# A change to a kernel

A Trainium2 kernel in raw Bass. Each change is traced through the code before it is run; then its result is given, and at the end why.

## The inputs

From the reference program:

~~~python
kernel_name = 'mk_xattn_ffn_d2_seqx_r8_0b6d4f'
~~~

The reference program's inputs, by name, type and shape:

~~~text
x: float32 [8, 128, 128]
ctx_1024: float32 [8, 128, 128]
fside_Bx16xSxS2_0: float32 [8, 16, 128, 128]
fside_SxS2_0: float32 [128, 128]
mask_BxS2_bf0: bool [8, 128]
L0_xattn_Wq: float32 [128, 128]
L0_xattn_bq: float32 [128]
L0_xattn_Wk: float32 [128, 128]
L0_xattn_bk: float32 [128]
L0_xattn_Wv: float32 [128, 128]
L0_xattn_bv: float32 [128]
L0_xattn_Wo: float32 [128, 128]
L0_xattn_bo: float32 [128]
L0_ffn_Wg: float32 [128, 8]
L0_ffn_W1: float32 [8, 128, 256]
L0_ffn_W2: float32 [8, 256, 128]
L1_xattn_Wq: float32 [128, 128]
L1_xattn_bq: float32 [128]
L1_xattn_Wk: float32 [128, 128]
L1_xattn_bk: float32 [128]
L1_xattn_Wv: float32 [128, 128]
L1_xattn_bv: float32 [128]
L1_xattn_Wo: float32 [128, 128]
L1_xattn_bo: float32 [128]
L1_ffn_ew: float32 [6, 3]
L1_ffn_act_w: float32 [6]
L1_ffn_We: float32 [20, 128, 128]
L1_ffn_be: float32 [20, 128]
L1_ffn_Wq: float32 [6, 128, 128]
L1_ffn_Wk: float32 [6, 128, 128]
L1_ffn_Wv: float32 [6, 128, 128]
L1_ffn_Wo: float32 [6, 128, 128]
L1_ffn_ln_g: float32 [128]
L1_ffn_ln_b: float32 [128]
~~~

## The kernel

This version passes the check below. Parts that the changes do not touch are left out, as marked.

~~~python
from contextlib import ExitStack
import concourse.bass as bass
from concourse import mybir
F32 = mybir.dt.float32
U8 = mybir.dt.uint8
U32 = mybir.dt.uint32
ALU = mybir.AluOpType
ACT = mybir.ActivationFunctionType
AX_X = mybir.AxisListType.X
NB = 8
T = 128
E = 128
H0, D0 = 16, 8
G1, H1 = 8, 8
NEXP, HID = 8, 256
H3, D3 = 8, 16
NODES = 6
SCALE0 = D0 ** -0.5
SCALE1 = 2 ** -0.5
SCALE3 = D3 ** -0.5
FS = 3
VW0 = 128 + D0
VW3 = 128 + D3
class Batch:
    def __init__(self, reg, off):
        self.reg, self.off = reg, off
        self.n = off if reg is None else 2 * reg + off
        self.p = off % 2
        self.turn = off // 2 if reg is None else reg + off // 2
    def before(self, k):
        if self.reg is None and self.off - k < 0:
            return None
        return self.earlier(k)
    def earlier(self, k):
        off = self.off - k
        if self.reg is None and not 0 <= off < NB:
            return None
        return Batch(self.reg, off)
def each_batch(step, lag, ahead_of={}):
    for t in range(0, NB + lag):
        if t in ahead_of:
            ahead_of[t]()
        step(Batch(None, t))
def node_sources(c):
    nsrc = min(c + 1, 5)
    first = sum(min(k + 1, 5) for k in range(c))
    snode = c - nsrc
    return (c, snode + 1, snode + nsrc // 2 + 1), (first + nsrc - 1, first, first + nsrc // 2)
def xattn_ffn_kernel(nc, x_h, ctxT_h, fside_h, mask_h, wa_h, wb_h, wc_h, wd_h, cols_h, rows_h, out_h):
    ctx = ExitStack()
    with ctx:
        def sb(name, shape, dt=F32):
            return ctx.enter_context(nc.sbuf_tensor(name, shape, dt))
        def sem(name):
            return ctx.enter_context(nc.semaphore(name))
        x_all = sb("x_all", [T, NB, E])
        ctxT = sb("ctxT", [E, NB, T])
        mask_u32 = sb("mask_u32", [T, NB * T // 4], U32)
        mask_u8 = mask_u32[:, :].bitcast(U8).rearrange("p (b t) -> p b t", t=T)
        wa = sb("wa", [E, 5, 128])
        wb = sb("wb", [E, 8 + 2 * NEXP * HID // 128 * 128])
        wc = sb("wc", [E, 4, 128])
        wd = sb("wd", [E, 8, NODES, 128])
        cols = sb("cols", [E, 64])
        rows = sb("rows", [T, 8, 128])
        wg = wb[:, 0:NEXP]
        w1 = wb[:, NEXP:NEXP + NEXP * HID].rearrange("p (k m) -> p k m", m=128)
        w2 = wb[:, NEXP + NEXP * HID:].rearrange("p (k m) -> p k m", m=128)
        bq_col, bk_col = cols[:, 0:1], cols[:, 1:2]
        ew = cols[:, 2:20].rearrange("p (c k) -> p c k", k=3)
        act_w = cols[:, 20:26]
        beT = cols[:, 26:44].rearrange("p (c k) -> p c k", k=3)
        bv_row, bo_row, bqkv1_row, bo1_row, g_row, b_row = (
            rows[:, 0, :], rows[:, 1, :], rows[:, 2:5, :], rows[:, 5, :], rows[:, 6, :], rows[:, 7, :])
        ident = sb("ident", [128, 128])
        bk_half = sb("bk_half", [128, 1])
        head0 = sb("head0", [128, H0])
        head3 = sb("head3", [128, H3])
        half3 = sb("half3", [128, H3 // 2])
        pair3 = sb("pair3", [128, 2])
        minus_half = sb("minus_half", [128, NB])
        iota8 = sb("iota8", [128, NEXP])
        half_am = sb("half_am", [T, T])
        pad_all = sb("pad_all", [T, NB, T])
        nodesT = sb("nodesT", [E, NODES + 1, NB, T])
        big_a = sb("big_a", [128, FS, H0 * T])
        big_b = sb("big_b", [128, 2, H0 * T])
        big_c = sb("big_c", [128, 2, H0 * T])
        big_d = sb("big_d", [128, H0 * T])
        def part(tile2, start, *shape):
            size = 1
            for n in shape:
                size *= n
            names = "abcd"[:len(shape)]
            return tile2[:, start:start + size].rearrange(
                "p (%s) -> p %s" % (" ".join(names), " ".join(names)), **dict(zip(names, shape)))
        flat_fs = big_a[:, :, :].rearrange("p a b -> p (a b)")
        flat_a, flat_b, flat_c = (t.rearrange("p a b -> p (a b)") for t in (big_a[:, 0:2, :], big_b[:, :, :], big_c[:, :, :]))
        stats_l = sb("stats_l", [T, 2, 2, 6])
        mv_l = sb("mv_l", [T, 2, 2, 2])
        veps_l = sb("veps_l", [T, 2, 2])
        rstd_l = sb("rstd_l", [T, 2, 2])
        nmr_l = sb("nmr_l", [T, 2, 2])
        xn_l = pad_all[:, 0:4, :].rearrange("p (a k) e -> p a k e", k=2)
        nmr_b = sb("nmr_b", [T, NB])
        xn1T = sb("xn1T", [E, 2, T])
        stats_a = sb("stats_a", [T, NB, 6])
        mv_a = sb("mv_a", [T, NB, 2])
        veps_a = sb("veps_a", [T, NB])
        rstd_a = sb("rstd_a", [T, NB])
        xnT_b, xn_b = nodesT[:, 1, :, :], nodesT[:, 2, :, :]
        xn_a, xnT_a = nodesT[:, 1, :, :], nodesT[:, 2, :, :]
        kT_all = nodesT[:, 3, :, :]
        qT_all, v_all = nodesT[:, 4, :, :], nodesT[:, 5, :, :]
        v_spread = sb("v_spread", [T, 2, 4 * VW0])
        am = sb("am", [T, 2, T])
        fs = part(flat_fs, 0, FS, H0, T)
        km = part(flat_b, 0, 2, H0, T)
        nmax = sb("nmax", [T, 2, H0])
        prob = part(flat_c, 0, 2, H0, T)
        den = sb("den", [T, 2, H0])
        rden = sb("rden", [T, 2, H0])
        probT = part(big_d, 0, H0, T)
        rrow = sb("rrow", [T, 2, E])
        r_bc = sb("r_bc", [E, 2, T])
        ctxn = sb("ctxn", [E, 2, T])
        xbo = sb("xbo", [T, 2, E])
# ... lines 128 to 156 left out
        km3 = part(flat_b, 0, 3, 2, T)
        nmax3 = sb("nmax3", [T, 2, H3])
        den3 = sb("den3", [T, 2, H3])
        rden3 = sb("rden3", [T, 2, H3])
        p3 = part(flat_c, 0, 2, H3, T)
        p3T = part(big_d, 0, H3, T)
        fin, fin2, xb = part(wb, 0, NB, E), part(wb, NB * E, NB, E), part(wb, 2 * NB * E, NB, E)
        ps = ctx.enter_context(nc.psum_tensor("ps", [128, 8, 512], F32))
# ... lines 165 to 168 left out
        for name in """zeroed ident_ready const_ready v_zeroed iota_ready passed half_am_ready pad_ready x_stats x_mv
# ... lines 170 to 175 left out
            c_ctx_ps c_ctx c_ctxT_ps c_ctxT c_o_ps c_x n_xnT_ps n_xnT f_w_ps f_scl f_w f_wres f_wo
            f_b_ps f_bias f_bres f_bout half_ready d_proj_ps d_qk d_v d_km d_s_ps d_max d_exp d_rden
            d_rrow d_pT_ps d_pT_act d_pT_dve d_r_ps d_r d_pv_ps d_ctxn d_o_ps d_node e_T_ps e_fin
            e_veps e_rstd e_g e_xb e_out out_done""".split():
            s[name] = sem(name)
        block = ctx.enter_context(nc.Block())
        def spread0(tile2):
            return tile2.rearrange("p (v x) -> p v x", x=VW0)[:, :, 0:128].rearrange(
                "p v (j u d) -> p v j u d", u=4, d=D0)[:, :, :, 0, :]
        def spread3(tile2):
            return tile2.rearrange("p (v x) -> p v x", x=VW3)[:, :, 0:128].rearrange(
                "p v (j u d) -> p v j u d", u=2, d=D3)[:, :, :, 0, :]
        FOLD_BANKS = (6, 7)
        STEPS = NB + 5
        NLAG = 3
        def turn_slots(n):
            return [(k, n - lag) for k, lag in enumerate((0, NLAG)) if 0 <= n - lag < NB]
        def ln_before(n):
            return sum(len(turn_slots(u)) for u in range(n))
        def turn_of(t, lag):
            return t - lag if 0 <= t - lag < NB + NLAG else None
        def batch(t, lag):
            return t - lag if 0 <= t - lag < NB else None
        ITEMS = [(c, b) for c in range(NODES) for b in range(NB)]
        NI = len(ITEMS)
        def over_items(step, first, end):
            for t in range(first, end):
                step(lambda k, t=t: t - k if 0 <= t - k < NI else None)
        def first_pair(i):
            return 2 * i % 3
        def second_pair(i):
            return (2 * i + 1) % 3
        def score_at(i, h):
            pair = first_pair(i) if h < 4 else second_pair(i)
            return 2 * pair + h // 2 % 2, 128 * (h % 2)
        def to_finish(at, k):
            i = at(k)
            return i % NB if i is not None and i // NB == NODES - 1 else None
        @block.sync
        def _(sp):
# ... lines 216 to 221 left out
            def load_fside(b):
                for half in range(2):
                    if b >= FS:
                        sp.wait_ge(s["a_exp"], 4 * (b - FS) + 2 * half + 2)
                    sp.dma_start(fs[:, b % FS, 8 * half:8 * half + 8, :],
                                 fside_h[b][:, 8 * half:8 * half + 8, :]).then_inc(fs_landed[b % FS][half], 16)
# ... lines 228 to 241 left out
        def _(pool):
# ... lines 243 to 247 left out
            pool.affine_select(out=ident[:, :], in_=ident[:, :], compare_op=ALU.not_equal, fill=1.0,
                               base=0, pattern=[[-1, 128]], channel_multiplier=1).then_inc(s["ident_ready"], 1)
            for tile, heads, width in ((head0, H0, D0), (head3, H3, D3)):
                pool.affine_select(out=tile[:, :], in_=tile[:, :], compare_op=ALU.is_ge, fill=0.0, base=0,
                                   pattern=[[-width, heads]], channel_multiplier=1).then_inc(s["zeroed"], 1)
            pool.wait_ge(s["zeroed"], 6)
            for tile, heads, width in ((head0, H0, D0), (head3, H3, D3)):
                pool.affine_select(out=tile[:, :], in_=tile[:, :], compare_op=ALU.is_ge, fill=0.0,
                                   base=width - 1, pattern=[[width, heads]],
# ... lines 257 to 259 left out
            pool.wait_ge(s["const_ready"], 2)
            pool.tensor_tensor(half3[:, :], head3[:, 0:H3 // 2], head3[:, H3 // 2:H3],
                               ALU.add).then_inc(s["half_ready"], 1)
            pool.wait_ge(s["half_ready"], 1)
            pool.tensor_tensor(pair3[:, :], half3[:, 0:2], half3[:, 2:4], ALU.add).then_inc(s["half_ready"], 1)
            pool.wait_ge(s["a_veps"], 1)
            pool.tensor_tensor(rstd_a[:, :], veps_a[:, :], minus_half[:, :], ALU.pow).then_inc(s["a_rstd"], 1)
            pool.wait_ge(ld["mask"], 16)
            pool.tensor_scalar(pad_all[:, :, :], mask_u8, -3.0e38, 3.0e38, ALU.mult,
# ... lines 269 to 272 left out
            def attn0(t):
                def mask_keys(b):
                    pool.wait_ge(s["a_k"], 2)
                    pool.wait_ge(s["a_s_ps"], 4 * b.n + 4)
                    pool.tensor_tensor(km[:, b.p, 8:16, :],
                                       kT_all[:, b.n, :].unsqueeze(1).to_broadcast([E, 8, T]),
                                       head0[:, 8:16].unsqueeze(2).to_broadcast([E, 8, T]),
                                       ALU.mult).then_inc(s["a_km_pool"], 1)
                def biases(b):
                    pool.wait_ge(s["a_bias"], 2 * b.n + 2)
                    pool.tensor_tensor(am[:, b.p, :], half_am[:, :], pad_all[:, b.n, :],
                                       ALU.add).then_inc(s["a_am"], 1)
                    pool.wait_ge(s["a_am"], b.n + 1)
# ... lines 286 to 290 left out
                cur = t.before(0)
                starts = t.reg is None and t.off == 0
                if starts:
                    biases(cur)
                if cur is not None:
                    mask_keys(cur)
                if (b := t.before(2)) is not None:
                    pool.wait_ge(s["a_x"], b.n + 1)
                    pool.wait_ge(ld["rows"], 16)
                    pool.tensor_tensor(xbo[:, b.p, :], x_all[:, b.n, :], bo_row, ALU.add).then_inc(s["a_xbo"], 1)
                if cur is not None and not starts:
                    biases(cur)
            def rstd_b(g):
                pool.wait_ge(s["b_veps"], g + 1)
                pool.tensor_tensor(rstd_a[:, 4 * g:4 * g + 4], veps_a[:, 4 * g:4 * g + 4], minus_half[:, 0:4],
                                   ALU.pow).then_inc(s["b_rstd"], 1)
            def experts_attn1(t):
                if (b := batch(t, 3)) is not None:
                    p = b % 2
                    pool.wait_ge(s["c_ev0"], b + 1)
                    pool.wait_ge(s["c_ev1"], b + 1)
                    pool.tensor_tensor(ev[:, p, 0:4, :], ev[:, p, 0:4, :], ev[:, p, 4:8, :],
                                       ALU.add).then_inc(s["c_ev"], 1)
                if (b := batch(t, 2)) is not None:
                    p = b % 2
                    pool.wait_ge(s["c_q"], b + 1)
                    qv = q1[:, p, :].rearrange("p (l h e) -> p l h e", h=H1, e=2)[:, :, :, 1]
                    kv = kv_all[:, b, 0, :].rearrange("p (s h e) -> p h s e", h=H1, e=2)[:, :, :, 1]
                    pool.tensor_tensor(
                        pr1[:, p, :].rearrange("p (l h s) -> p l h s", h=H1, s=G1),
                        qv.unsqueeze(3).to_broadcast([T, G1, H1, G1]),
                        kv.unsqueeze(1).to_broadcast([T, G1, H1, G1]), ALU.mult).then_inc(s["c_pr1"], 1)
                    pool.wait_ge(s["c_pr0"], b + 1)
                    pool.wait_ge(s["c_pr1"], b + 1)
                    if b >= 2:
                        pool.wait_ge(s["c_exp"], b - 1)
                    pool.tensor_tensor(sc1[:, p, :], pr0[:, p, :], pr1[:, p, :], ALU.add).then_inc(s["c_sc"], 1)
                if (b := batch(t, 1)) is not None:
                    pool.wait_ge(s["b_ym"], 2 * b + 2)
                    y = ytmp[:, b % 2, :, :]
                    pool.tensor_tensor(y[:, 0:4, :], y[:, 0:4, :], y[:, 4:8, :], ALU.add).then_inc(s["b_add"], 1)
                if (b := batch(t, 2)) is not None:
                    p = b % 2
                    pool.wait_ge(s["c_exp"], b + 1)
                    if b >= 2:
                        pool.wait_ge(s["c_ctx_ps"], b - 1)
                    vv = kv_all[:, b, 1, :].rearrange("p (s h e) -> p h s e", h=H1, e=2)[:, :, :, 1]
                    pool.tensor_tensor(
                        ev[:, p, :, :].rearrange("p s (l h e) -> p l h s e", h=H1, e=2)[:, :, :, :, 1],
                        e1[:, p, :].rearrange("p (l h s) -> p l h s", h=H1, s=G1),
                        vv.unsqueeze(1).to_broadcast([T, G1, H1, G1]), ALU.mult).then_inc(s["c_ev1"], 1)
                if (n := turn_of(t, 1)) is not None:
                    first, end = turn_slots(n)[0][0], turn_slots(n)[-1][0] + 1
                    pool.wait_ge(s["l_veps"], n + 1)
                    if n >= 2:
                        pool.wait_ge(s["l_xn"], ln_before(n - 1))
                    pool.tensor_tensor(rstd_l[:, n % 2, first:end], veps_l[:, n % 2, first:end],
                                       minus_half[:, first:end], ALU.pow).then_inc(s["l_rstd"], 1)
                if t == 0:
                    rstd_b(1)
            def nodes(at):
                if (i := at(4)) is not None:
                    pool.wait_ge(s["d_rden"], i + 1)
                    if i >= 2:
                        pool.wait_ge(s["d_r_ps"], i - 1)
                    pool.tensor_copy(rrow[:, i % 2, :].rearrange("p (h d) -> p h d", d=D3),
                                     rden3[:, i % 2, :].unsqueeze(2).to_broadcast([T, H3, D3])).then_inc(s["d_rrow"], 1)
                if (i := at(0)) is not None:
                    c, b = ITEMS[i]
                    pool.wait_ge(s["d_qk"], i + 1)
                    if i >= 3:
                        pool.wait_ge(s["d_s_ps"], 4 * (i - 2))
                    pool.tensor_tensor(km3[:, i % 3, :, :],
                                       qk[:, b, 1, :].unsqueeze(1).to_broadcast([E, 2, T]),
                                       pair3[:, :].unsqueeze(2).to_broadcast([E, 2, T]),
                                       ALU.mult).then_inc(s["d_km"], 1)
                if (b := to_finish(at, 7)) is not None:
                    pool.tensor_tensor(xb[:, b, :], x_all[:, b, :], b_row, ALU.add).then_inc(s["e_xb"], 1)
                    pool.wait_ge(s["e_veps"], b + 1)
                    pool.tensor_tensor(rstd_a[:, b:b + 1], veps_a[:, b:b + 1], minus_half[:, 0:1],
                                       ALU.pow).then_inc(s["e_rstd"], 1)
            pool.sem_inc(s["a_bias"], 4)
            each_batch(attn0, 2, {NB: lambda: rstd_b(0)})
            pool.wait_ge(s["half_ready"], 2)
            for t in range(STEPS):
                experts_attn1(t)
            over_items(nodes, 0, NI + 8)
        @block.tensor
        def _(pe):
            pe.sem_inc(s["a_s_ps"], 8)
            pe.wait_ge(s["ident_ready"], 1)
            pe.wait_ge(ld["wa"], 16)
            pe.wait_ge(ld["ctx"], 16)
            for n in range(2):
                pe.matmul(ps[:, 4 + n, :], wa[:, 1, :], ctxT[:, 4 * n:4 * n + 4, :],
                          start=True, stop=True).then_inc(s["a_proj_ps"], 1)
            for b in range(NB):
                pe.wait_ge(s["a_xn"], b + 1)
                pe.transpose(ps[:, b // 4, 128 * (b % 4):128 * (b % 4) + 128], xn_a[:, b, :],
                             ident[:, :]).then_inc(s["a_xnT_ps"], 1)
            for n in range(2):
                for b in range(4 * n, 4 * n + 4):
                    last = pe.matmul(ps[:, 6 + n, 128 * (b % 4):128 * (b % 4) + 128], ctxT[:, b, :], wa[:, 2, :],
                                     start=True, stop=True)
                last.then_inc(s["a_v_ps"], 1)
                pe.wait_ge(s["a_xnT"], n + 1)
                pe.matmul(ps[:, 2 + n, :], wa[:, 0, :], xnT_a[:, 4 * n:4 * n + 4, :],
                          start=True, stop=True).then_inc(s["a_proj_ps"], 1)
            pe.wait_ge(s["a_q"], 2)
            pe.wait_ge(s["a_v"], 2)
            pe.wait_ge(s["a_k"], 2)
            pe.sem_inc(s["a_pT_ps"], 4)
            pe.sem_inc(s["a_pv_ps"], 1)
            def fold_bias(c):
                pe.wait_ge(ld_wd[c], 16)
                pe.wait_ge(ld["cols"], 16)
                for k in range(3):
                    last = pe.matmul(ps[:, 6, 128 + 3 * c + k:129 + 3 * c + k], wd[:, 4 + k, c, :],
                                     beT[:, c, k:k + 1], start=True, stop=True)
                last.then_inc(s["f_b_ps"], 1)
            def attn0(t):
                front, back, done = t.before(1), t.before(2), t.before(3)
                def scores(b, k):
                    if k == 0:
                        pe.wait_ge(s["a_km_dve"], b.n + 1)
                    if k == 2:
                        pe.wait_ge(s["a_km_pool"], b.n + 1)
                    pe.wait_ge(s["a_nmax"], 4 * b.n + k + 1)
                    pe.matmul(ps[:, k, :], qT_all[:, b.n, :], km[:, b.p, 4 * k:4 * k + 4, :],
                              start=True, stop=True).then_inc(s["a_s_ps"], 1)
                def turn(b, k):
                    pe.wait_ge(s["a_exp"], 4 * b.n + k + 1)
                    pe.wait_ge(s["a_pT_dve" if k % 2 == 0 else "a_pT_act"], 2 * b.n + k // 2 + 2)
                    for h in range(4):
                        last = pe.transpose(ps[:, 4 + k % 2, 128 * h:128 * h + 128], prob[:, b.p, 4 * k + h, :],
                                            ident[:, :])
                    last.then_inc(s["a_pT_ps"], 1)
# ... lines 428 to 495 left out
            def gates(g):
                bank = 6 if g else 2
                pe.wait_ge(s["kv"], 4)
                pe.wait_ge(s["b_xnT"], g + 1)
                for b in range(4 * g, 4 * g + 4):
                    last = pe.matmul(ps[:, bank, NEXP * (b % 4):NEXP * (b % 4) + NEXP], xnT_b[:, b, :], wg,
                                     start=True, stop=True)
                last.then_inc(s["b_gate_ps"], 1)
            def experts_in(b, k):
                if 4 * b + k >= 2:
                    pe.wait_ge(s["b_relu"], 4 * b + k - 1)
                for m in range(4):
                    last = pe.matmul(ps[:, k % 2, 128 * m:128 * m + 128], w1[:, 4 * k + m, :], xnT_b[:, b, :],
                                     start=True, stop=True)
                last.then_inc(s["b_h_ps"], 1)
            def experts_start():
                pe.wait_ge(ld["wb"], 16)
                pe.wait_ge(s["b_xnT"], 1)
                experts_in(0, 0)
                experts_in(0, 1)
            def experts_attn1(t):
                def experts_out(b, k):
                    pe.wait_ge(s["b_h2"], 4 * b + k + 1)
                    if k % 2 == 0 and b >= 1:
                        pe.wait_ge(s["b_ym"], 2 * b - 1 + k // 2)
                    for e in (2 * k, 2 * k + 1):
# ... lines 522 to 545 left out
                if prev is not None:
                    experts_out(prev, 3)
                if cur is not None and t:
                    experts_in(cur, 0)
                if back1 is not None:
# ... lines 551 to 554 left out
                if t == 2:
                    gates(1)
                if cur is not None and t:
                    experts_in(cur, 1)
                if back1 is not None:
# ... lines 560 to 589 left out
                n = turn_of(t, 1)
                if n is not None and n >= NLAG:
                    pe.wait_ge(s["l_xn"], ln_before(n + 1))
                    pe.wait_ge(s["c_ctx"], min(t - 2, NB))
                    pe.wait_ge(s["b_x"], min(t, NB))
                    pe.transpose(ps[:, 3, 128:256], xn_l[:, n % 2, 1, :], ident[:, :]).then_inc(s["n_xnT_ps"], 1)
            def nodes(at):
                def turn(i, k):
                    pe.wait_ge(s["d_exp"], 8 * i + 8)
                    for h in range(4):
                        last = pe.transpose(ps[:, 2 * second_pair(i) + k, 128 * h:128 * h + 128],
                                            p3[:, i % 2, 4 * k + h, :], ident[:, :])
                    last.then_inc(s["d_pT_ps"], 1)
                def scores(i):
                    c, b = ITEMS[i]
                    pe.wait_ge(s["d_km"], i + 1)
                    if i >= 1:
                        pe.wait_ge(s["d_exp"], 8 * (i - 1) + 4)
                    if i >= 2:
                        pe.wait_ge(s["d_pT_dve"], i - 1)
# ... lines 610 to 614 left out
                        pe.matmul(ps[:, bank, 0:256], qk[32 * j:32 * j + 32, b, 0, :],
                                  km3[32 * j:32 * j + 32, i % 3, :, :],
                                  start=True, stop=True).then_inc(s["d_s_ps"], 1)
                back = at(4)
                if back is not None:
                    turn(back, 0)
                    turn(back, 1)
                if at(0) is not None or at(5) is not None:
                    if at(1) is not None:
                        pe.wait_ge(s["d_v"], at(1) + 1)
                    if at(6) is not None:
                        pe.wait_ge(s["d_node"], at(6) + 1)
                if (i := at(5)) is not None:
                    c, b = ITEMS[i]
                    (sq, _, _), _ = node_sources(c)
                    pe.wait_ge(s["f_wres"], 1)
                    pe.matmul(ps[:, 6, 384:512], wres[:, c, :], nodesT[:, sq, b, :], start=True, stop=False)
                    pe.wait_ge(s["d_ctxn"], i + 1)
                    pe.matmul(ps[:, 6, 384:512], wo3[:, c, :], ctxn[:, i % 2, :], start=False,
                              stop=True).then_inc(s["d_o_ps"], 1)
                if (i := at(0)) is not None:
                    c, b = ITEMS[i]
                    (sq, sk, sv), _ = node_sources(c)
                    if c:
                        pe.wait_ge(s["d_node"], i - NB + 1)
                    else:
                        pe.wait_ge(s["n_xnT"], b + 1)
                    pe.matmul(ps[:, 6, 0:128], wf[:, c, 0, :], nodesT[:, sq, b, :], start=True, stop=True)
                    pe.matmul(ps[:, 6, 128:256], wf[:, c, 1, :], nodesT[:, sk, b, :], start=True, stop=True)
                    pe.matmul(ps[:, 6, 256:384], nodesT[:, sv, b, :], wf[:, c, 2, :], start=True,
                              stop=True).then_inc(s["d_proj_ps"], 1)
                if (i := at(2)) is not None:
                    scores(i)
                if back is not None:
                    pe.wait_ge(s["d_rrow"], back + 1)
                    if back >= 1:
                        pe.wait_ge(s["d_ctxn"], back)
                    pe.transpose(ps[:, 7, 128:256], rrow[:, back % 2, :], ident[:, :]).then_inc(s["d_r_ps"], 1)
                if (b := to_finish(at, 6)) is not None:
                    pe.wait_ge(s["d_node"], min(NI - NB + b + 2, NI))
                    if b >= 1:
                        pe.wait_ge(s["e_fin"], b)
                    pe.transpose(ps[:, 7, 384:512], nodesT[:, NODES, b, :], ident[:, :]).then_inc(s["e_T_ps"], 1)
                if back is not None:
                    b = back % NB
                    pe.wait_ge(s["d_pT_dve"], back + 1)
                    pe.wait_ge(s["d_pT_act"], back + 1)
                    pe.wait_ge(s["d_r"], back + 1)
                    if (n := to_finish(at, 6)) is not None:
                        pe.wait_ge(s["e_fin"], n + 1)
                    for u in range(2):
                        for j in range(4):
                            last = pe.matmul(ps[32 * j:32 * j + 32, 7, 0:128],
                                             v3[:, b, 128 * u + 32 * j:128 * u + 32 * j + 32],
                                             p3T[:, 2 * j + u, :], start=(u == 0), stop=(u == 1))
                    last.then_inc(s["d_pv_ps"], 1)
            each_batch(attn0, 3, {NB + 1: lambda: (keys_values1((0, 1)), turn_experts(0)),
                                  NB + 2: lambda: keys_values1((2, 3))})
            gates(0)
            for t in range(STEPS):
                experts_attn1(t)
            over_items(nodes, 0, NI + 8)
        @block.scalar
        def _(act):
            act.wait_ge(ld["wa"], 16)
            act.activation(half_am[:, :], wa[:, 4, :], ACT.Copy, scale=0.5).then_inc(s["half_am_ready"], 1)
            act.wait_ge(ld["cols"], 16)
            act.activation(bk_half[:, :], bk_col, ACT.Copy, scale=0.5 * SCALE0).then_inc(s["a_bk"], 1)
            act.wait_ge(s["a_bk"], 1)
            for n in range(2):
                act.wait_ge(s["a_proj_ps"], n + 1)
                act.activation(kT_all[:, 4 * n:4 * n + 4, :], ps[:, 4 + n, :], ACT.Identity, bias=bk_half[:, 0:1],
                               scale=0.5 * SCALE0).then_inc(s["a_k"], 1)
            for n in range(2):
                act.wait_ge(s["a_xnT_ps"], 4 * n + 4)
                act.activation(xnT_a[:, 4 * n:4 * n + 4, :], ps[:, n, :], ACT.Copy).then_inc(s["a_xnT"], 1)
            for n in range(2):
                act.wait_ge(s["a_proj_ps"], 3 + n)
                act.activation(qT_all[:, 4 * n:4 * n + 4, :], ps[:, 2 + n, :], ACT.Identity,
# ... lines 694 to 696 left out
            def attn0(t):
                front, back = t.before(1), t.before(2)
                def turned(b, k):
                    act.wait_ge(s["a_pT_ps"], 4 * b.n + k + 5)
                    act.wait_ge(s["a_pv_ps"], b.n + 1)
                    act.activation(probT[:, 4 * k:4 * k + 4, :], ps[:, 5, :], ACT.Copy).then_inc(s["a_pT_act"], 1)
                def exps(b, k):
                    act.wait_ge(s["a_nmax"], 4 * b.n + k + 5)
                    for h in range(4 * k, 4 * k + 4):
                        last = act.activation(prob[:, b.p, h, :], fs[:, b.n % FS, h, :], ACT.Exp, scale=-1.0,
                                              bias=nmax[:, b.p, h:h + 1], accum_out=den[:, b.p, h:h + 1])
                    last.then_inc(s["a_exp"], 1)
# ... lines 709 to 721 left out
                if back is not None:
                    turned(back, 3)
                    act.wait_ge(s["a_r_ps"], back.n + 1)
                    act.activation(r_bc[:, back.p, :], ps[:, 6, 0:128], ACT.Copy).then_inc(s["a_r"], 1)
                if front is not None:
                    exps(front, 3)
            def norm_experts(g):
                act.wait_ge(s["b_nmr"], g)
                for b in range(4 * g, 4 * g + 4):
                    act.activation(xn_b[:, b, :], x_all[:, b, :], ACT.Identity, bias=nmr_b[:, b:b + 1],
                                   scale=rstd_a[:, b:b + 1]).then_inc(s["b_xn"], 1)
            def turned_experts(g):
                act.wait_ge(s["b_xnT_ps"], 4 * g + 4)
                act.activation(xnT_b[:, 4 * g:4 * g + 4, :], ps[:, 6 * g, :], ACT.Copy).then_inc(s["b_xnT"], 1)
            def gate_exps(g):
                act.wait_ge(s["b_gsub"], g + 1)
                act.activation(ge[:, 4 * g:4 * g + 4, :], ge[:, 4 * g:4 * g + 4, :], ACT.Exp).then_inc(s["b_gexp"], 1)
            def relu(b, k):
                act.wait_ge(s["b_h_ps"], 4 * b + k + 1)
                if 4 * b + k >= 2:
                    act.wait_ge(s["b_h2"], 4 * b + k - 1)
                act.activation(relu_h[:, k % 2, :, :], ps[:, k % 2, :], ACT.Relu).then_inc(s["b_relu"], 1)
            def square(b, k):
                act.wait_ge(s["b_relu"], 4 * b + k + 1)
                if b >= 2 and k == 0:
                    act.wait_ge(s["b_y_ps"], 2 * b - 2)
                act.activation(h2[:, b % 2, 4 * k:4 * k + 4, :], relu_h[:, k % 2, :, :],
                               ACT.Square).then_inc(s["b_h2"], 1)
            def experts_attn1(t):
                cur, prev, cur1, back1 = (batch(t, k) for k in range(4))
                if cur1 is not None:
                    act.wait_ge(s["c_xnT_ps"], cur1 + 1)
                    if cur1 >= 2:
                        act.wait_ge(s["c_q_ps"], cur1 - 1)
                    act.activation(xn1T[:, cur1 % 2, :], ps[:, 2, 0:128], ACT.Copy).then_inc(s["c_xnT"], 1)
                if prev is not None:
                    relu(prev, 3)
                if (b := batch(t, 5)) is not None:
                    act.wait_ge(s["n_xnT_ps"], b + 1)
                    act.activation(nodesT[:, 0, b, :], ps[:, 3, 128:256], ACT.Copy).then_inc(s["n_xnT"], 1)
                if prev is not None:
                    square(prev, 3)
                if t == 2:
                    turned_experts(1)
                if back1 is not None:
                    act.wait_ge(s["c_ctxT_ps"], back1 + 1)
                    if back1 >= 2:
                        act.wait_ge(s["c_o_ps"], back1 - 1)
                    act.activation(ctx1T[:, back1 % 2, :], ps[:, 2, 256:384], ACT.Copy).then_inc(s["c_ctxT"], 1)
                if cur is not None and t:
                    relu(cur, 0)
                if cur1 is not None:
                    act.wait_ge(s["c_sub"], cur1 + 1)
                    if cur1 >= 2:
                        act.wait_ge(s["c_ev"], cur1 - 1)
                        act.wait_ge(s["c_l"], cur1 - 1)
                    act.activation(e1[:, cur1 % 2, :], sc1[:, cur1 % 2, :], ACT.Exp,
                                   scale=SCALE1).then_inc(s["c_exp"], 1)
                if cur is not None and t:
                    relu(cur, 1)
                if cur is not None:
                    square(cur, 0)
                    square(cur, 1)
                    relu(cur, 2)
                    square(cur, 2)
                if t == 0:
                    gate_exps(0)
                if t == 1:
                    norm_experts(1)
                if t == 2:
                    gate_exps(1)
                if (n := turn_of(t, 1)) is not None:
                    act.wait_ge(s["l_nmr"], n + 1)
                    turned = ("c_xnT_ps", "n_xnT_ps")
                    for k, b in turn_slots(n):
                        if b >= 2:
                            act.wait_ge(s[turned[k]], b - 1)
                        act.activation(xn_l[:, n % 2, k, :], x_all[:, b, :], ACT.Identity,
                                       bias=nmr_l[:, n % 2, k:k + 1],
                                       scale=rstd_l[:, n % 2, k:k + 1]).then_inc(s["l_xn"], 1)
            def nodes(at):
                def exps(i, k):
                    act.wait_ge(s["d_max"], 2 * i + k + 1)
                    if i >= 2:
                        act.wait_ge(s["d_pT_ps"], 2 * i - 3 + k)
                        act.wait_ge(s["d_rden"], i - 1)
                    for h in range(4):
                        bank, col = score_at(i, 4 * k + h)
                        act.activation(p3[:, i % 2, 4 * k + h, :], ps[:, bank, col:col + 128], ACT.Exp,
                                       bias=nmax3[:, i % 2, 4 * k + h:4 * k + h + 1],
                                       accum_out=den3[:, i % 2, 4 * k + h:4 * k + h + 1]).then_inc(s["d_exp"], 1)
                if (i := at(3)) is not None:
                    exps(i, 0)
                if (i := at(4)) is not None:
                    act.wait_ge(s["d_pT_ps"], 2 * i + 2)
                    if i >= 1:
                        act.wait_ge(s["d_pv_ps"], i)
                    act.activation(p3T[:, 4:8, :], ps[:, 2 * second_pair(i) + 1, :], ACT.Copy).then_inc(s["d_pT_act"], 1)
                if (b := to_finish(at, 6)) is not None:
                    act.wait_ge(s["e_T_ps"], b + 1)
                if (i := at(4)) is not None:
                    act.wait_ge(s["d_r_ps"], i + 1)
                    act.activation(r_bc[:, i % 2, :], ps[:, 7, 128:256], ACT.Copy).then_inc(s["d_r"], 1)
                if (b := to_finish(at, 6)) is not None:
                    act.activation(fin[:, b, :], ps[:, 7, 384:512], ACT.Copy).then_inc(s["e_fin"], 1)
                if (i := at(3)) is not None:
                    exps(i, 1)
            each_batch(attn0, 2, {NB + 1: lambda: turned_experts(0)})
            for t in range(STEPS):
                experts_attn1(t)
            over_items(nodes, 0, NI + 8)
        @block.vector
        def _(dve):
            for k in range(NEXP):
                dve.memset(iota8[:, k:k + 1], float(k)).then_inc(s["iota_ready"], 1)
            dve.wait_ge(ld["x"], 16)
            for b in range(NB):
                dve.bn_stats(stats_a[:, b, :], x_all[:, b, :]).then_inc(s["x_stats"], 1)
            for b in range(NB):
                dve.wait_ge(s["x_stats"], b + 1)
                dve.bn_aggr(mv_a[:, b, :], stats_a[:, b, :]).then_inc(s["x_mv"], 1)
            dve.wait_ge(s["x_mv"], NB)
            dve.tensor_scalar(veps_a[:, :], mv_a[:, :, 1], 1e-5, None, ALU.add).then_inc(s["a_veps"], 1)
            dve.wait_ge(s["a_rstd"], 1)
            for b in range(NB):
                dve.tensor_scalar(xn_a[:, b, :], x_all[:, b, :], mv_a[:, b, 0:1], rstd_a[:, b:b + 1],
                                  ALU.subtract, ALU.mult).then_inc(s["a_xn"], 1)
            dve.wait_ge(ld["rows"], 16)
            for n in range(2):
                dve.wait_ge(s["a_v_ps"], n + 1)
                dve.tensor_tensor(v_all[:, 4 * n:4 * n + 4, :], ps[:, 6 + n, :].rearrange("p (b e) -> p b e", e=E),
                                  bv_row.unsqueeze(1).to_broadcast([T, 4, E]), ALU.add).then_inc(s["a_v"], 1)
            dve.wait_ge(s["const_ready"], 2)
            dve.wait_ge(s["v_zeroed"], 1)
            dve.wait_ge(s["a_v"], 2)
            dve.sem_inc(s["a_nmax"], 4)
            dve.sem_inc(s["a_pT_dve"], 2)
            dve.sem_inc(s["a_x"], 2)
            dve.sem_inc(s["a_rden"], 1)
            def attn0(t):
                front, back, done = t.before(1), t.before(2), t.before(3)
                def turned(b, k):
                    dve.wait_ge(s["a_pT_ps"], 4 * b.n + k + 5)
                    dve.wait_ge(s["a_pv_ps"], b.n + 1)
                    dve.tensor_copy(probT[:, 4 * k:4 * k + 4, :].rearrange("p h t -> p (h t)"),
                                    ps[:, 4, :]).then_inc(s["a_pT_dve"], 1)
# ... lines 868 to 880 left out
                if done is not None:
                    dve.wait_ge(s["a_pv_ps"], done.n + 2)
                    dve.wait_ge(s["a_r"], done.n + 2)
                    dve.tensor_tensor(ctxn[:, done.p, :], ps[:, 7, 0:128], r_bc[:, done.p, :],
                                      ALU.mult).then_inc(s["a_ctxn"], 1)
                if back is not None:
                    dve.wait_ge(s["a_exp"], 4 * back.n + 4)
                    dve.reciprocal(rden[:, back.p, :], den[:, back.p, :]).then_inc(s["a_rden"], 1)
                    turned(back, 0)
                    dve.wait_ge(s["a_rden"], back.n + 2)
# ... lines 891 to 915 left out
            def keys_values1(pieces):
                for n in pieces:
                    dve.wait_ge(s["kv_ps"], n + 1)
                    dve.tensor_tensor(kv_all[:, 2 * n:2 * n + 2, :, :],
                                      ps[:, 2 + n % 2, :].rearrange("p (b k e) -> p b k e", k=2, e=E),
                                      bqkv1_row[:, 1:3, :].unsqueeze(1).to_broadcast([T, 2, 2, E]),
                                      ALU.add).then_inc(s["kv"], 1)
            def fold_scales():
                for k, f in ((0, 1.0), (1, SCALE3), (2, 1.0)):
                    dve.tensor_scalar(scl[:, :, k], ew[:, :, k], f, None, ALU.mult).then_inc(s["f_scl"], 1)
            def fold_biases():
                dve.wait_ge(s["f_b_ps"], NODES)
                dve.wait_ge(s["a_r"], NB + 1)
                dve.wait_ge(s["f_scl"], 3)
                dve.tensor_tensor(bias3[:, :, :], ps[:, 6, 128:128 + 3 * NODES].rearrange("p (c k) -> p c k", k=3),
                                  scl[:, :, :], ALU.mult).then_inc(s["f_bias"], 1)
            def fold_outputs():
                for c in range(NODES):
                    dve.wait_ge(ld_wd[c], 16)
                dve.tensor_tensor(wo3[:, :, :], wd[:, 3, :, :], act_w.unsqueeze(2).to_broadcast([E, NODES, 128]),
                                  ALU.mult).then_inc(s["f_wo"], 1)
                dve.tensor_tensor(bias_res[:, :], beT[:, :, 0], ew[:, :, 0], ALU.mult).then_inc(s["f_bres"], 1)
            def fold_residuals():
                dve.tensor_tensor(wres[:, :, :], wd[:, 7, :, :], ew[:, :, 0:1].to_broadcast([E, NODES, 128]),
                                  ALU.mult).then_inc(s["f_wres"], 1)
# ... lines 941 to 961 left out
            def means_experts(g):
                dve.wait_ge(s["b_rstd"], g + 1)
                dve.scalar_tensor_tensor(out=nmr_b[:, 4 * g:4 * g + 4], in0=mv_a[:, 4 * g:4 * g + 4, 0], scalar=-1.0,
                                         in1=rstd_a[:, 4 * g:4 * g + 4], op0=ALU.mult,
                                         op1=ALU.mult).then_inc(s["b_nmr"], 1)
            def norm_experts(g):
                dve.wait_ge(s["b_rstd"], g + 1)
                for b in range(4 * g, 4 * g + 4):
                    dve.tensor_scalar(xn_b[:, b, :], x_all[:, b, :], mv_a[:, b, 0:1], rstd_a[:, b:b + 1],
                                      ALU.subtract, ALU.mult).then_inc(s["b_xn"], 1)
            def gate_logits(g):
                four = slice(4 * g, 4 * g + 4)
                logits = ps[:, 6 if g else 2, 0:4 * NEXP].rearrange("p (b e) -> p b e", e=NEXP)
                dve.wait_ge(s["b_gate_ps"], g + 1)
                dve.tensor_reduce(gmax[:, four], logits, AX_X, ALU.max).then_inc(s["b_gmax"], 1)
                dve.wait_ge(s["b_gmax"], g + 1)
                dve.tensor_tensor(ge[:, four, :], logits, gmax[:, four].unsqueeze(2).to_broadcast([T, 4, NEXP]),
                                  ALU.subtract).then_inc(s["b_gsub"], 1)
            def gate_weights(g):
# ... lines 981 to 1003 left out
                dve.wait_ge(s["b_gden"], 2 * g + 2)
                dve.reciprocal(grden[:, four], gden[:, four]).then_inc(s["b_rgden"], 1)
                dve.wait_ge(s["b_sel"], 3 * g + 2)
                dve.tensor_tensor(gsel[:, four, :], gsel[:, four, :], gsel2[:, four, :], ALU.add).then_inc(s["b_sel"], 1)
                dve.wait_ge(s["b_sel"], 3 * g + 3)
                dve.tensor_tensor(comb[:, four, :], gsel[:, four, :], ge[:, four, :], ALU.mult).then_inc(s["b_comb"], 1)
            def experts_attn1(t):
# ... lines 1011 to 1022 left out
                def norm_stats(n, slot, b):
                    dve.sem_inc(s["passed"], 1)
                    dve.bn_stats(stats_l[:, n % 2, slot, :], x_all[:, b, :]).then_inc(s["l_stats"], 1)
                def norm_mean(n, slot, count):
                    dve.wait_ge(s["l_stats"], count)
                    dve.sem_inc(s["passed"], 1)
                    dve.bn_aggr(mv_l[:, n % 2, slot, :], stats_l[:, n % 2, slot, :]).then_inc(s["l_mv"], 1)
                def stats_done(n):
                    return min(n + 1, NB) + max(0, min(n + 1 - NLAG, NB))
# ... lines 1032 to 1049 left out
                if (b := back1) is not None:
# ... lines 1051 to 1053 left out
                    dve.wait_ge(s["c_l"], b + 1)
                    dve.reciprocal(rl1[:, p, :], l1[:, p, :]).then_inc(s["c_rl"], 1)
                    dve.wait_ge(s["c_rl"], b + 1)
                    dve.wait_ge(s["c_ctx_ps"], b + 1)
# ... lines 1058 to 1085 left out
                    dve.wait_ge(s["b_x_ps"], b + 1)
                    dve.tensor_tensor(x_all[:, b, :], ps[:, 3, 256:384], x_all[:, b, :], ALU.add).then_inc(s["b_x"], 1)
                    dve.wait_ge(s["b_x"], b + 1)
                    norm_stats(n, 0, b)
                    norm_mean(n, 0, stats_done(n))
                if n is not None:
                    first, end = turn_slots(n)[0][0], turn_slots(n)[-1][0] + 1
                    dve.wait_ge(s["l_mv"], stats_done(n))
                    dve.tensor_scalar(veps_l[:, n % 2, first:end], mv_l[:, n % 2, first:end, 1], 1e-5, None,
                                      ALU.add).then_inc(s["l_veps"], 1)
                if (b := back1) is not None:
                    dve.wait_ge(s["c_o_ps"], b + 1)
                    dve.tensor_tensor(x_all[:, b, :], ps[:, 2, 384:512], x_all[:, b, :],
                                      ALU.add).then_inc(s["c_x"], 1)
                if (b := cur1) is not None:
                    p = b % 2
                    dve.wait_ge(s["c_exp"], b + 1)
                    if b >= 2:
                        dve.wait_ge(s["c_ctx_ps"], b - 1)
                    vv = kv_all[:, b, 1, :].rearrange("p (s h e) -> p h s e", h=H1, e=2)[:, :, :, 0]
                    dve.tensor_tensor(
                        ev[:, p, :, :].rearrange("p s (l h e) -> p l h s e", h=H1, e=2)[:, :, :, :, 0],
                        e1[:, p, :].rearrange("p (l h s) -> p l h s", h=H1, s=G1),
                        vv.unsqueeze(1).to_broadcast([T, G1, H1, G1]), ALU.mult).then_inc(s["c_ev0"], 1)
                if (b := back1) is not None:
                    dve.wait_ge(s["c_x"], b + 1)
                    norm_stats(b + NLAG, 1, b)
                if n is not None:
                    if n >= 2:
                        dve.wait_ge(s["l_xn"], ln_before(n - 1))
                    dve.wait_ge(s["l_rstd"], n + 1)
                    dve.scalar_tensor_tensor(out=nmr_l[:, n % 2, first:end], in0=mv_l[:, n % 2, first:end, 0], scalar=-1.0,
                                             in1=rstd_l[:, n % 2, first:end], op0=ALU.mult,
                                             op1=ALU.mult).then_inc(s["l_nmr"], 1)
                if (b := back1) is not None:
                    norm_mean(b + NLAG, 1, stats_done(b + NLAG - 1) + 1)
            def nodes(at):
                back = at(4)
                if back is not None:
                    dve.wait_ge(s["d_exp"], 8 * back + 8)
                    if back >= 2:
                        dve.wait_ge(s["d_rrow"], back - 1)
                    dve.reciprocal(rden3[:, back % 2, :], den3[:, back % 2, :]).then_inc(s["d_rden"], 1)
                    dve.wait_ge(s["d_pT_ps"], 2 * back + 1)
                    if back >= 1:
                        dve.wait_ge(s["d_pv_ps"], back)
                    dve.tensor_copy(p3T[:, 0:4, :].rearrange("p h t -> p (h t)"),
                                    ps[:, 2 * second_pair(back), :]).then_inc(s["d_pT_dve"], 1)
                if (i := at(0)) is not None:
                    dve.wait_ge(s["d_proj_ps"], i + 1)
                if (i := at(5)) is not None:
                    c, b = ITEMS[i]
                    dve.wait_ge(s["d_o_ps"], i + 1)
                    dve.tensor_scalar(nodesT[:, c + 1, b, :], ps[:, 6, 384:512], bias_out[:, c:c + 1], None,
                                      ALU.add).then_inc(s["d_node"], 1)
                if (i := at(0)) is not None:
                    c, b = ITEMS[i]
                    dve.tensor_tensor(qk[:, b, :, :], ps[:, 6, 0:256].rearrange("p (k t) -> p k t", t=T),
                                      bias3[:, c, 0:2].unsqueeze(2).to_broadcast([E, 2, T]),
                                      ALU.add).then_inc(s["d_qk"], 1)
                    dve.tensor_copy(spread3(v3[:, b, :]),
                                    ps[:, 6, 256:384].rearrange("p (j v d) -> p v j d", v=2, d=D3)).then_inc(s["d_v"], 1)
                if (b := to_finish(at, 7)) is not None:
                    dve.wait_ge(s["e_fin"], b + 1)
                    dve.bn_stats(stats_a[:, b, :], fin[:, b, :]).then_inc(s["x_stats"], 1)
                    dve.wait_ge(s["x_stats"], 2 * NB + b + 1)
                    dve.bn_aggr(mv_a[:, b, :], stats_a[:, b, :]).then_inc(s["x_mv"], 1)
                    dve.wait_ge(s["x_mv"], 2 * NB + b + 1)
                    dve.tensor_scalar(veps_a[:, b:b + 1], mv_a[:, b, 1:2], 1e-6, None, ALU.add).then_inc(s["e_veps"], 1)
                if (i := at(2)) is not None:
                    for k, pair in enumerate((first_pair(i), second_pair(i))):
                        dve.wait_ge(s["d_s_ps"], 4 * i + 2 * k + 2)
                        dve.tensor_reduce(nmax3[:, i % 2, 4 * k:4 * k + 4].rearrange("p (j h) -> p j h", h=2),
                                          ps[:, 2 * pair:2 * pair + 2, 0:256].rearrange("p j (h k) -> p j h k", k=T),
                                          AX_X, ALU.max, negate=True).then_inc(s["d_max"], 1)
                if (b := to_finish(at, 7)) is not None:
                    dve.scalar_tensor_tensor(out=fin[:, b, :], in0=fin[:, b, :], scalar=mv_a[:, b, 0:1], in1=g_row,
                                             op0=ALU.subtract, op1=ALU.mult).then_inc(s["e_g"], 1)
                    dve.wait_ge(s["e_g"], b + 1)
                    dve.wait_ge(s["e_rstd"], b + 1)
                    dve.wait_ge(s["e_xb"], b + 1)
                    dve.scalar_tensor_tensor(out=fin2[:, b, :], in0=fin[:, b, :], scalar=rstd_a[:, b:b + 1],
                                             in1=xb[:, b, :], op0=ALU.mult, op1=ALU.add).then_inc(s["e_out"], 1)
                if back is not None:
                    dve.wait_ge(s["d_pv_ps"], back + 1)
                    dve.wait_ge(s["d_r"], back + 1)
                    if back >= 2:
                        dve.wait_ge(s["d_o_ps"], back - 1)
                    dve.tensor_tensor(ctxn[:, back % 2, :], ps[:, 7, 0:128], r_bc[:, back % 2, :],
                                      ALU.mult).then_inc(s["d_ctxn"], 1)
            each_batch(attn0, 3, {NB: lambda: stats_experts(0),
                                  NB + 1: lambda: (norm_experts(0), keys_values1((0, 1)), fold_scales()),
                                  NB + 2: lambda: (keys_values1((2, 3)), fold_outputs(), fold_biases())})
            dve.wait_ge(s["iota_ready"], NEXP)
            dve.wait_ge(s["v_zeroed"], 2)
            gate_logits(0)
            gate_weights(0)
            for t in range(STEPS):
                experts_attn1(t)
            over_items(nodes, 0, NI + 8)
def kernel(**inputs):
    import numpy as np
    import concourse.bacc as bacc
    from concourse.bass_utils import run_bass_kernel_spmd
    a = {k: np.asarray(v) for k, v in inputs.items()}
    def by_row(rows_of):
        return np.ascontiguousarray(np.concatenate([r.reshape(128, -1) for r in rows_of], axis=1))
    def on_all(v):
        return np.broadcast_to(v.reshape(1, -1), (128, v.size))
    edges = [node_sources(c)[1] for c in range(NODES)]
    we = a["L1_ffn_We"]
    arrays = {
        "x": np.ascontiguousarray(a["x"].transpose(1, 0, 2)),
        "ctxT": np.ascontiguousarray(a["ctx_1024"].transpose(2, 0, 1)),
        "fside": np.ascontiguousarray(a["fside_Bx16xSxS2_0"].transpose(0, 2, 1, 3)),
        "mask": np.ascontiguousarray(np.broadcast_to(a["mask_BxS2_bf0"].view(np.uint32).reshape(1, -1),
                                                         (128, NB * T // 4))),
        "wa": by_row([a["L0_xattn_Wq"].T, a["L0_xattn_Wk"].T, a["L0_xattn_Wv"].T, a["L0_xattn_Wo"].T,
                      a["fside_SxS2_0"]]),
        "wb": by_row([a["L0_ffn_Wg"], a["L0_ffn_W1"].transpose(1, 0, 2),
                      a["L0_ffn_W2"].reshape(NEXP * HID // 128, 128, E).transpose(1, 0, 2)]),
        "wc": by_row([a["L1_xattn_" + k].T for k in ("Wq", "Wk", "Wv", "Wo")]),
        "wd": by_row([we[e[k]].T for k in range(3) for e in edges]
# ... lines 1209 to 1219 left out
    args = [nc.dram_tensor("in_" + k, v.shape, mybir.dt.from_np(v.dtype), kind="ExternalInput").ap()
            for k, v in arrays.items()]
    out = nc.dram_tensor("out", (T, NB, E), F32, kind="ExternalOutput").ap()
# ... lines 1223 to 1226 left out
~~~

## The check

Each version is built for the chip and then run in the instruction-level simulator with its race detector on. The run must end, and the outputs must be finite and agree with the reference within bounds. A version can fail by a data race, a semaphore race, a deadlock, NaN or inf, wrong values, a read of memory that it has not written, or a refusal by the build. The simulator fills memory that was never written with NaN and refuses most reads of bytes that still belong to an earlier tile.

## Change 1, to the kernel above

~~~diff
--- before.py
+++ after.py
@@ -81,6 +81,7 @@
         minus_half = sb("minus_half", [128, NB])
         iota8 = sb("iota8", [128, NEXP])
         half_am = sb("half_am", [T, T])
+        minus_one = half_am[:, 0:H3]
         pad_all = sb("pad_all", [T, NB, T])
         nodesT = sb("nodesT", [E, NODES + 1, NB, T])
         big_a = sb("big_a", [128, FS, H0 * T])
@@ -350,6 +351,9 @@
                     rstd_b(1)
             def nodes(at):
                 if (i := at(4)) is not None:
+                    pool.wait_ge(s["d_exp"], 8 * i + 8)
+                    pool.tensor_tensor(rden3[:, i % 2, :], den3[:, i % 2, :], minus_one[:, :],
+                                       ALU.pow).then_inc(s["d_rden"], 1)
                     pool.wait_ge(s["d_rden"], i + 1)
                     if i >= 2:
                         pool.wait_ge(s["d_r_ps"], i - 1)
@@ -372,6 +376,8 @@
             pool.sem_inc(s["a_bias"], 4)
             each_batch(attn0, 2, {NB: lambda: rstd_b(0)})
             pool.wait_ge(s["half_ready"], 2)
+            pool.memset(minus_one[:, :], -1.0).then_inc(s["half_ready"], 1)
+            pool.wait_ge(s["half_ready"], 3)
             for t in range(STEPS):
                 experts_attn1(t)
             over_items(nodes, 0, NI + 8)
@@ -651,6 +657,8 @@
                         pe.wait_ge(s["d_ctxn"], back)
                     pe.transpose(ps[:, 7, 128:256], rrow[:, back % 2, :], ident[:, :]).then_inc(s["d_r_ps"], 1)
                 if (b := to_finish(at, 6)) is not None:
+                    if back is not None:
+                        pe.wait_ge(s["d_r"], back + 1)
                     pe.wait_ge(s["d_node"], min(NI - NB + b + 2, NI))
                     if b >= 1:
                         pe.wait_ge(s["e_fin"], b)
@@ -819,7 +827,7 @@
                     act.activation(p3T[:, 4:8, :], ps[:, 2 * second_pair(i) + 1, :], ACT.Copy).then_inc(s["d_pT_act"], 1)
                 if (b := to_finish(at, 6)) is not None:
                     act.wait_ge(s["e_T_ps"], b + 1)
-                if (i := at(4)) is not None:
+                if (i := at(4)) is not None and i % 2 == 0:
                     act.wait_ge(s["d_r_ps"], i + 1)
                     act.activation(r_bc[:, i % 2, :], ps[:, 7, 128:256], ACT.Copy).then_inc(s["d_r"], 1)
                 if (b := to_finish(at, 6)) is not None:
@@ -1122,10 +1130,6 @@
             def nodes(at):
                 back = at(4)
                 if back is not None:
-                    dve.wait_ge(s["d_exp"], 8 * back + 8)
-                    if back >= 2:
-                        dve.wait_ge(s["d_rrow"], back - 1)
-                    dve.reciprocal(rden3[:, back % 2, :], den3[:, back % 2, :]).then_inc(s["d_rden"], 1)
                     dve.wait_ge(s["d_pT_ps"], 2 * back + 1)
                     if back >= 1:
                         dve.wait_ge(s["d_pv_ps"], back)
@@ -1166,6 +1170,9 @@
                     dve.wait_ge(s["e_xb"], b + 1)
                     dve.scalar_tensor_tensor(out=fin2[:, b, :], in0=fin[:, b, :], scalar=rstd_a[:, b:b + 1],
                                              in1=xb[:, b, :], op0=ALU.mult, op1=ALU.add).then_inc(s["e_out"], 1)
+                if back is not None and back % 2:
+                    dve.wait_ge(s["d_r_ps"], back + 1)
+                    dve.tensor_copy(r_bc[:, back % 2, :], ps[:, 7, 128:256]).then_inc(s["d_r"], 1)
                 if back is not None:
                     dve.wait_ge(s["d_pv_ps"], back + 1)
                     dve.wait_ge(s["d_r"], back + 1)
~~~

### Trace

**Step 1. The hunks, in order.**
- Hunk 1: the name `minus_one` becomes a view of the first 8 columns of `half_am` (H3 = 8), fp32 [128, 8].
- Hunk 2: the Pool engine in `nodes` now waits on `d_exp` and computes `rden3 = den3 ** minus_one`, incrementing `d_rden`.
- Hunk 3: Pool fills `minus_one` with -1.0 after `attn0`. This increments `half_ready` to 3, followed by a wait.
- Hunk 4: the tensor engine waits for `d_r` at `back + 1` before the finishing transpose into bank 7, columns 384:512 (`e_T_ps`).
- Hunk 5: the scalar engine copies `r_bc` only for even items.
- Hunk 6: the vector engine loses the reciprocal with its `d_exp` and `d_rrow` waits.
- Hunk 7: the vector engine copies `r_bc` for odd items from bank 7, columns 128:256, incrementing `d_r`.

**Step 2. Who else holds the bytes of `minus_one`?** The scalar engine writes `half_am` before `attn0`. Its printed reader is Pool's `biases`: `pool.tensor_tensor(am[:, b.p, :], half_am[:, :], pad_all...)`. The memset follows all of `attn0` on Pool. The Trainium skill's GPSIMD page says that consecutive Pool instructions are no barrier between cores. Here, though, each core owns the same 16 partitions in the reads and in the memset. Moreover, `biases` waits on `a_am` after that read. The memset increments `half_ready` from 2 to 3 and `pool.wait_ge(s["half_ready"], 3)` closes the later read. Part of `biases` is left out, so an unseen reader there is not judged. Values are -1.0 throughout, and `den3` is a sum of exponentials, so the power is finite.

**Step 3. The moved reciprocal.** Is `den3` complete when Pool reads it? Each `exps` call gives four `d_exp` increments, so item i is complete at 8i + 8, which Pool awaits. Is `den3` overwritten early? Item i in `exps` waits for `d_rden` at i - 1, which is item i - 2's count in the same parity slot. That holds.

Is `rden3` overwritten while the `rrow` copy of item i - 2 still reads it? Both instructions are on Pool, on the same partitions. There is also a chain. The tensor engine's transpose of `rrow` for i - 2 waits for `d_rrow` at i - 1, and precedes `turn(i - 1, ...)` on the same queue. The scalar engine's p3T copy for i - 1 waits for `d_pT_ps` at 2i and precedes `exps(i, 1)`. Pool waits for that exponent. The removed `d_rrow` wait is therefore covered. The copy to `rrow` waits for `d_rden` at i + 1 on Pool's own increment, so the read after write is closed.

**Step 4. Two engines incrementing `d_r`.** Can a later item's increment stand in for an earlier one? Item 0: the scalar engine waits for `d_r_ps` at 1 and raises `d_r` to 1. The tensor engine's PV group for item 0 waits `d_r` at 1. The transpose of item 1 comes after that on the queue. The vector engine waits for `d_r_ps` at 2 and raises `d_r` to 2. A middle trip, item 21, needs `d_r_ps` 22, which follows the PV wait for `d_r` at 21. The increments are strictly in turn, so no swap is possible.

**Step 5. `r_bc` and bank 7 for odd items.** Does the vector engine overwrite `r_bc[:, 1, :]` while `ctxn` of item i - 2 reads it? The transpose of item i waits for `d_ctxn` at i, that is item i - 1 done, so the slot is free. Its PSUM read of bank 7 lies between `d_r_ps` and the PV group, which waits for `d_r`. The finishing transpose now also waits for `d_r`, so no tensor write to bank 7 meets the vector read. The scalar engine's `fin` read comes after `e_T_ps`, hence after the odd copy. The copy is fp32 from PSUM to SBUF, which is legal for the vector engine.

**Step 6. Does the vector engine block itself before an odd copy?** In trip t with back = t - 4, it waits for `d_r_ps` after its `d_pT_dve`, `d_node`, `d_qk`, `d_v` and `d_max` work. The tensor engine reaches the `rrow` transpose after projection and scores, which those earlier instructions feed. Pool's `d_rrow` needs `d_exp` from the scalar engine's previous trip. No cycle appears for t below 46. `to_finish(at, 6)` is None there, so the new tensor wait is not executed.

**Step 7. The first finishing trip.** NI = 48, and `to_finish` requires i // 8 == 5, so at(6) = 40 at t = 46, giving b = 0. There back = at(4) = 42, which is even.

The tensor engine issues, in order: the `rrow` transpose (`d_r_ps` to 43); then `pe.wait_ge(s["d_r"], back + 1)`, meaning `d_r` at least 43; then the transpose that raises `e_T_ps` to 1.

The scalar engine's trip 46 in order: `exps(43, 0)`; the p3T copy of item 42; then `act.wait_ge(s["e_T_ps"], b + 1)`, meaning at least 1; then the `d_r_ps` wait and the `r_bc` copy that raises `d_r` from 42 to 43.

Could the count 43 come from elsewhere? Items 0 to 41 give exactly 42. The vector engine's next odd increment is item 43, and it waits for `d_r_ps` at 44, whose transpose stands behind the blocked wait on the tensor queue. Could `e_T_ps` be raised elsewhere? The only printed increment is the finishing transpose, behind the same wait.

So the tensor engine needs `d_r` = 43 from the scalar engine, and the scalar engine needs `e_T_ps` = 1 from the tensor engine. Each wait stands before the instruction that would release the other, and neither queue passes its own wait. The cycle does not depend on timing.

**Step 8. Remaining place.** An odd trip such as t = 47 (back = 43) would have no such cycle, since the vector engine's copy does not wait for `e_T_ps`. It is never reached. Left-out lines in `nodes` lie inside the tensor engine's `scores` and do not change the two waits.

**Step 9. Weighing.** The operands, the moved reciprocal, the shared `d_r` count and bank 7 close. The cycle at trip 46 is certain on every schedule, and no printed line gives an earlier fault. The forecast is that the run stops in a deadlock between the tensor and scalar engines at item 42, before any finished output is written.

Verdict before the run: it deadlocks (chance of passing: 2 in 100).

### Result

The version deadlocked.

~~~text
DeadlockException: Deadlock detected!
simulate(): machine quiescent with 6 timeline(s) still parked — deadlock:
  Core 0: ACT waits for PE, PE waits for ACT.
  Core 0: ACT is stuck at I-5348 (EventSemaphore, just before kernel.py:832): e_T_ps (Sem246) is 0 and must be >= 1. PE I-3789 (Matmult, kernel.py:665) would add 1, but comes 1 instruction after I-3788, where PE is stuck; 7 more instructions would add to it.
  Core 0: PE is stuck at I-3788 (EventSemaphore, just before kernel.py:665): d_r (Sem241) is 42 and must be >= 43. ACT I-5349 (Activation, kernel.py:832) would add 1, but comes 1 instruction after I-5348, where ACT is stuck; 5 more instructions would add to it.
  Core 0: PL is stuck at I-740 (TensorTensor, kernel.py:355): d_exp (Sem234) is 348 and must be >= 352. ACT I-5354 (Activation, kernel.py:818) would add 1, but comes 4 instructions after I-5348, where ACT is stuck; 35 more instructions would add to it.
  Core 0: DVE is stuck at I-7218 (EventSemaphore, just before kernel.py:1181): d_pv_ps (Sem242) is 42 and must be >= 43. PE I-3801 (Matmult, kernel.py:675) would add 1, but comes 11 instructions after I-3788, where PE is stuck; 5 more instructions would add to it.
  Core 0: SP is stuck at I-93 (DMACopy, kernel.py:240): e_out (Sem252) is 0 and must be >= 1. DVE I-7242 (TensorScalarPtr, kernel.py:1171) would add 1, but comes 15 instructions after I-7218, where DVE is stuck; 7 more instructions would add to it.
~~~

## Trying a fix

Step 7 of the trace found this fault. PE is parked with `d_r` at 42, needing 43 for item 42. ACT is parked with `e_T_ps` at 0, needing 1. Since PE now waits for `d_r` first, the repair can place ACT's `e_T_ps` wait after its `r_bc` copy, directly before `fin`.

~~~diff
--- before.py
+++ after.py
@@ -826,10 +826,9 @@
                         act.wait_ge(s["d_pv_ps"], i)
                     act.activation(p3T[:, 4:8, :], ps[:, 2 * second_pair(i) + 1, :], ACT.Copy).then_inc(s["d_pT_act"], 1)
-                if (b := to_finish(at, 6)) is not None:
-                    act.wait_ge(s["e_T_ps"], b + 1)
                 if (i := at(4)) is not None and i % 2 == 0:
                     act.wait_ge(s["d_r_ps"], i + 1)
                     act.activation(r_bc[:, i % 2, :], ps[:, 7, 128:256], ACT.Copy).then_inc(s["d_r"], 1)
                 if (b := to_finish(at, 6)) is not None:
+                    act.wait_ge(s["e_T_ps"], b + 1)
                     act.activation(fin[:, b, :], ps[:, 7, 384:512], ACT.Copy).then_inc(s["e_fin"], 1)
                 if (i := at(3)) is not None:
~~~

ACT can raise `d_r` to 43, then PE transposes, then ACT copies `fin`. PE's `d_r` wait still separates either engine's bank 7 read from the finishing transpose, and `fin` still waits for its data. On odd trips DVE's copy needs only `e_fin` from the previous trip, so no second cycle appears. The last two finishing trips have no item in `back` and depend on `d_node`. The remaining risk is a hazard in the untested tail. Chance of passing: 91 in 100.

The patched version passed the check.

The pass confirms that the cycle is gone, with bank 7 still ordered by PE's `d_r` wait and ACT's `e_T_ps` wait before `fin`; the patched version was not run on a chip. It cures the fault and keeps the whole change: the `r_bc` copy now comes before the finishing transpose, as the change's own PE wait requires. The forecast's "needs only `e_fin` from the previous trip" is false: `e_rstd`, `e_xb` and `d_r_ps` waits also precede the odd copy.

## Why change 1 failed

The deciding rule comes from the code and the message: each queue stops at a wait whose release lies behind the other's. Before the change, ACT's `e_T_ps` wait alone kept its bank 7 read behind the finishing transpose, and PE did not wait for the copy there. The Trainium skill's debugging page lists unsatisfiable semaphore waits as a cause of hangs, so a chip would likely hang too (not run).

The trace in hindsight. The forecast was right, and step 7 decided it, down to the trip, the item and both counts. The 348 in the message also fits: 8 × 43 + 4, with `exps(43, 0)` done and `exps(43, 1)` not. Step 2 left an unseen part of `biases` unjudged. Steps 2 to 6, on the power, the shared `d_r` count and the odd copies, and step 8, on odd trips, are supported in the simulator by the patched version, which keeps the lines they judge; that does not settle them for a chip. Step 8's "It is never reached" is too broad for trip 47: the message has Pool parked there, waiting for `d_exp` at 352 for item 43. It holds for ACT, PE and DVE, which stop in trip 46.

To carry over. When a wait on another engine's semaphore is added, check whether the engine that raises it waits, before that increment in its queue, for something issued after the new wait, directly or through other engines. Where the work is split between engines, as here by parity, check each case. Include the trips where a late stage such as `to_finish` first becomes active.
